# A change to a kernel

A Trainium2 kernel in raw Bass. Each change is traced through the code before it is run; then its result is given, and at the end why.

## The inputs

From the reference program:

~~~python
kernel_name = 'mk_xattn_ffn_d1_seqx_r4_4917d7'
~~~

The reference program's inputs, by name, type and shape:

~~~text
x: float32 [16, 256, 256]
ctx_768: float32 [16, 256, 192]
L0_xattn_w_q: float32 [256, 1024]
L0_xattn_w_k: float32 [192, 1024]
L0_xattn_w_v: float32 [192, 1024]
L0_xattn_w_o: float32 [1024, 256]
L0_xattn_b_o: float32 [256]
L0_ffn_router_w: float32 [256, 8]
L0_ffn_router_b: float32 [8]
L0_ffn_w1: float32 [8, 256, 1024]
L0_ffn_b1: float32 [8, 1024]
L0_ffn_w2: float32 [8, 1024, 256]
L0_ffn_b2: float32 [8, 256]
~~~

## The kernel

This version passes the check below. Parts that the changes do not touch are left out, as marked.

~~~python
from contextlib import ExitStack
import concourse.bass as bass
from concourse import mybir
F32 = mybir.dt.float32
F32R = mybir.dt.float32r
BF16 = mybir.dt.bfloat16
I32 = mybir.dt.int32
ALU = mybir.AluOpType
ACT = mybir.ActivationFunctionType
AX = mybir.AxisListType
P = 128
B, S, D = 16, 256, 256
CD = 192
HD = 64
INNER = 1024
PAIRS = INNER // P
ST = S // P
DC = D // P
NE, HID = 8, 1024
HC = HID // P
N = B * S
CAP = -(-N * 5 // (NE * 4))
ET = CAP // P
EPS = 1e-5
SCALE = HD ** -0.5
BIG = 65536.0
ID, GATE = D, D + 1
ROW = D + 1 + NE
HALF = CAP // 2
PERIODS = B * PAIRS // 2
PER_B = PAIRS // 2
UNITS = 4
XRING = 4
TURNS = -(-ET // 2)
TURN_AFTER = (3, 5, 7)
WSPLITS = 4
SPLITS = [(0, 0, 256), (1, 0, 256), (0, 256, 512), (1, 256, 512), (0, 512, 1024), (1, 512, 1024)]
VSPLITS = [(2, 0, 512), (2, 512, 1024), (3, 0, 512), (3, 512, 1024)]
assert CAP == ET * P and CAP % 2 == 0 and HALF <= 512
def timeline():
    def steps(names, n):
        return [(name, n) for name in names.split()]
    xt, q, k = "xt xt_hi xt_lo", "q q_hi q_lo", "k k_hi k_lo"
    half = ("inv0 norm0 norm1", "inv1 norm2 norm3")
    pv = "pv a_hi a_lo"
    out = steps("ln1_stats ln1_root ctx ln1", 0) + steps("split_hi split_lo", 0) + steps("split_hi split_lo", 1)
    out += [("warm", 28), *steps(xt, 0), ("warm", 8)]
    out += steps("split_hi split_lo", 2) + steps("split_hi split_lo", 3) + steps(q, 0) + steps(k, 0)
    out += [*steps("q q_hi", 1), ("vsplit", 0), ("ctx", 1), *steps("scores max0 max1 exp0", 0), ("q_lo", 1),
            *steps("max2 max3", 0), ("split_hi", 4), *steps(k, 1), ("exp1", 0), ("split_lo", 4),
            *steps("exp2 exp3 v v_sb", 0), ("split_hi", 5), *steps(half[0], 0)]
    for m in range(1, PERIODS - 2):
        b, r = divmod(m, PER_B)
        out += steps("scores max0 max1 exp0 exp1", m)
        if r == 1 and 3 <= b:
            out += [("rank", b - 3)]
        if r == 1 and 2 <= b:
            out += [("x2add", ST * (b - 2) + 1)]
        out += [("split_lo", 5)] if m == 1 else []
        out += steps("max2 max3", m)
        out += steps(pv, m - 2) if m >= 2 else []
        if 3 <= b:
            out += {0: [("bias", b - 3)], 2: [("slot", b - 3)]}.get(r, [])
        if r == 1 and 2 <= b:
            out += steps("ln2_stats ln2_root", b - 2) + steps(q, m + 1) + steps(half[1], m - 1)
        else:
            out += steps(half[1], m - 1) + (steps("ln1_stats ln1_root", 1) if m == 1 else []) + steps(q, m + 1)
        if 3 <= b:
            out += {0: [("shift", b - 3)], 2: [("keys", b - 3)]}.get(r, [])
        out += steps("turn0 copy0", m - 1) + [("exp2", m)] + steps(k, m + 1) + steps(half[0], m)
        out += steps("turn1 copy1", m - 1) + steps("exp3 v", m)
        if r == 0 and b + 1 < B:
            out += [("ctx", b + 1)]
        out += {1: [("vsplit", 1)], 2: [("ln1", 1), ("constants", 0)], 3: [("residual", 0), ("residual", 1)],
                4: [("vsplit", 2)], 5: [("vsplit", 3)]}.get(m, [])
        if 3 <= b:
            out += {0: steps("gate_exp gate", b - 3), 3: steps("pick scatter", b - 3)}.get(r, [])
        if r == 1 and 2 <= b:
            out += [("ln2", b - 2)]
        if r == 3 and b + 2 < B:
            out += [("ln1", b + 2), ("residual", b + 2)]
        out += [*steps("turn2 copy2", m - 1), ("v_sb", m)]
        if r == (1 if b else 2) and b + 1 < B:
            out += steps(xt, b + 1)
        if r == 2 and 2 <= b:
            out += steps("x2t x2t_sb", b - 2)
        if r == 2 and b + 2 < B:
            out += steps("ln1_stats ln1_root", b + 2)
        if r == 2 and 1 <= b:
            out += steps("o x2add", ST * (b - 1))
        if r == 0 and 2 <= b:
            out += [("o", ST * (b - 2) + 1)]
        if r == 3 and 2 <= b:
            out += [("logits", b - 2)]
        out += steps("turn3 copy3", m - 1)
        if r == 1 and 3 <= b:
            out += [("pos", b - 3)]
    c, d, e, m = B - 3, B - 2, B - 1, PERIODS - 2
    out += [*steps("scores max0 max1 exp0 exp1 max2 max3", m), *steps(pv, m - 2), ("slot", c - 1),
            *steps(half[1], m - 1), *steps(q, m + 1), ("keys", c - 1), *steps("turn0 copy0", m - 1), ("exp2", m),
            *steps(k, m + 1), *steps("x2t x2t_sb", c), *steps(half[0], m), *steps("turn1 copy1", m - 1),
            *steps("exp3 v", m), *steps("logits bias shift", c), *steps(half[1], m), *steps("turn2 copy2", m - 1),
            ("v_sb", m), *steps("o", ST * d), *steps("gate_exp gate", c), ("w_hi", 0), ("w_hi", 1),
            ("x2add", ST * d), ("rank", c), *steps("turn3 copy3", m - 1)]
    m += 1
    out += [("w_lo", 0), ("w_lo", 1), *steps("scores max0 max1 exp0 exp1 max2 max3", m), ("pv", m - 2), ("pos", c),
            ("a_hi", m - 2), *steps("turn0 copy0", m - 1), ("exp2", m), *steps("pick scatter", c - 1),
            ("a_lo", m - 2), *steps("turn1 copy1", m - 1), ("exp3", m), *steps(half[0], m),
            *steps("turn2 copy2", m - 1), *steps("turn3 copy3", m - 1), *steps("v v_sb", m), *steps("slot keys", c),
            *steps("turn0 copy0", m), *steps("turn1 copy1", m), *steps(half[1], m), ("o", ST * d + 1),
            ("pick", c), ("x2add", ST * d + 1), *steps("ln2_stats ln2_root", d), *steps(pv, m - 1),
            *steps("turn2 copy2", m), *steps("turn3 copy3", m), *steps(pv, m), ("ln2", d),
            ("w_hi", 2), ("w_hi", 3), *steps("o x2add", ST * e), *steps("o x2add", ST * e + 1),
            *steps("ln2_stats ln2_root", e), ("scatter", c), *steps("x2t x2t_sb logits", d), ("warm", 14),
            *steps("bias shift gate_exp gate", d), ("ln2", e), ("rank", d), *steps("x2t x2t_sb", e),
            *steps("pos slot keys", d), ("logits", e), ("warm", 18), *steps("bias shift gate_exp", e),
            *steps("pick scatter", d), *steps("gate rank pos slot keys pick scatter", e),
            ("w_lo", 2), ("w_lo", 3), ("warm", 90)]
    assert len(set(out)) == len(out)
    return out
def w_piece(w, cut):
    n = w.shape[1] // (WSPLITS // 2)
    return w[:, cut * n:(cut + 1) * n, :]
TIMELINE = timeline()
WORK_BANKS = 3
TURN_BANK = (4, 0, 1, 4)
WORKS = [(s, n) for s, n in TIMELINE if s in ("xt", "q", "k", "v", "pv", "o", "x2t", "logits", "pos")]
WORK_READ = {"xt": "xt_lo", "q": "q_lo", "k": "k_lo", "v": "v_sb", "pv": "a_lo", "o": "x2", "x2t": "x2t_sb",
             "logits": "biased", "pos": "slots"}
def build(nc, x, ctxt, wq, wk, wv, wo, bo, rw, rb, w1, b1, w2, b2, out):
    es = ExitStack()
    with es:
        sems = {}
        def sem(name):
            if name not in sems:
                sems[name] = es.enter_context(nc.semaphore("s_" + name))
            return sems[name]
        def sb(stack, name, shape, dt=F32):
            return stack.enter_context(nc.sbuf_tensor(name, [P, *shape], dt))
        psum = es.enter_context(nc.psum_tensor("psum", [P, 8, 512], F32))
        table = nc.dram_tensor("slot_table", [NE * CAP, ROW], F32, kind="Internal").ap()
        ident = sb(es, "ident", [P])
# ... lines 143 to 161 left out
        probt = sb(rest, "probt", [2, UNITS, ST, S])
# ... lines 163 to 171 left out
        x2t = sb(rest, "x2t", [DC, S])
        bo_all = sb(rest, "bo_all", [D])
        rwt = sb(rest, "rwt", [DC, NE])
# ... lines 175 to 193 left out
        rank, slot, valid, lowkey, highkey = (sb(rest, n, [ST, NE])
                                              for n in ("rank", "slot", "valid", "lowkey", "highkey"))
        chosen = sb(rest, "chosen", [ST, NE], BF16)
        before = sb(rest, "before", [NE], BF16)
        pick, same = (sb(rest, n, [2, ST]) for n in ("pick", "same"))
# ... lines 199 to 220 left out
        def piece(which, lo, hi, place):
            if which == 3:
                half, part = lo // 512, slice(lo // P, hi // P)
                return wo_raw[:, half, :, :], woh[:, part, :], wol[:, part, :]
            return (place.rearrange("p (k n) -> p k n", k=2), (wqh, wkh, wvh)[which][:, :, lo:hi],
                    (wql, wkl, wvl)[which][:, :, lo:hi])
        def pieces(at):
            return piece(*SPLITS[at], raw[at])
        def vpieces(at):
            return piece(*VSPLITS[at], vraw[at % 2])
        out_rows = out
        block = es.enter_context(nc.Block())
        def all_scattered(eng):
            for r in range(3):
                eng.wait_ge(sem(f"scatter{r}"), 16 * 2 * ST * ((B + 2 - r) // 3))
        def all_stored(eng):
            eng.wait_ge(sem("spare_clear"), 16)
            for r in range(2):
                eng.wait_ge(sem(f"x2_out{r}"), 16 * B // 2)
        def rows_ready(eng, e, u):
            if e == 0:
                eng.wait_ge(sem(f"rows_first{u}"), 16)
            else:
                eng.wait_ge(sem(f"rows_in{e % 2}"), 16 * ((e + 1) // 2))
        @block.sync
        def _(sp):
            def load_x(b):
                if b >= XRING:
                    sp.wait_ge(sem("x2"), ST * (b - XRING + 1))
                sp.dma_start(xin[:, b % XRING, :, :], x[b].rearrange("(t p) d -> p t d", p=P))\
                  .then_inc(sem(f"x_in{b % XRING}"), 16)
            def load_ctx(b):
                if b >= 2:
                    sp.wait_ge(sem("ctx"), b - 1)
                cols = slice(b * S, (b + 1) * S)
                sp.dma_start(c0[:, b % 2, :], ctxt[0:P, cols]).then_inc(sem(f"ctx_in{b % 2}"), 16)
                for h in range(2):
                    sp.dma_start(c1[h * HD:(h + 1) * HD, b % 2, :], ctxt[P:CD, cols])\
                      .then_inc(sem(f"ctx_in{b % 2}"), 16)
            def load_piece(which, lo, hi, dst, done):
                w = (wq, wk, wv, wo)[which]
                if which == 0:
                    sp.dma_start(dst, w[:, lo:hi].rearrange("(k p) n -> p k n", p=P)).then_inc(sem(done), 16)
                elif which == 3:
                    sp.dma_start(dst, w[lo:hi, :].rearrange("(k p) n -> p k n", p=P)).then_inc(sem(done), 16)
                else:
                    sp.dma_start(dst[:, 0, :], w[0:P, lo:hi]).then_inc(sem(done), 16)
                    for h in range(2):
                        sp.dma_start(dst[h * HD:(h + 1) * HD, 1, :], w[P:CD, lo:hi]).then_inc(sem(done), 16)
            def load_split(at):
                load_piece(*SPLITS[at], pieces(at)[0], f"w_in{at}")
            def load_vsplit(at):
                load_piece(*VSPLITS[at], vpieces(at)[0], f"v_in{at}")
# ... lines 274 to 299 left out
            def load_w(e):
                if e >= 1:
                    sp.wait_ge(sem("wsplit_hi"), WSPLITS * e)
                    sp.wait_ge(sem("wsplit_lo"), WSPLITS * e)
                sp.dma_start(w1r[:, :, :], w1[e].rearrange("(k p) n -> p k n", p=P)).then_inc(sem("w1_in"), 16)
                sp.dma_start(w2r[:, :, :], w2[e].rearrange("(k p) n -> p k n", p=P)).then_inc(sem("w2_in"), 16)
# ... lines 306 to 342 left out
        def _(pool):
            done = [0]
            def link(ins):
                done[0] += 1
                ins.then_inc(sem("pool"), 1)
                pool.wait_ge(sem("pool"), done[0])
            def link_as(name, ins):
                ins.then_inc(sem(name), 1)
                told[name] = told.get(name, 0) + 1
                pool.wait_ge(sem(name), told[name])
# ... lines 353 to 380 left out
            def vsplit(w):
                pool.wait_ge(sem(f"v_in{w}"), 48 if VSPLITS[w][0] == 2 else 16)
                whole, head, rest_ = vpieces(w)
                link(pool.tensor_copy(head, whole))
                pool.tensor_tensor(rest_, whole, head.bitcast(F32), ALU.subtract).then_inc(sem("vsplit"), 1)
            def split_w(piece):
                part, cut = divmod(piece, WSPLITS // 2)
                pool.wait_ge(sem("wsplit_hi"), piece + 1)
                pool.tensor_tensor(w_piece((w1l, w2l)[part][0], cut), w_piece((w1r, w2r)[part], cut),
                                   w_piece((w1h, w2h)[part][0], cut).bitcast(F32), ALU.subtract)\
                    .then_inc(sem("wsplit_lo"), 1)
            def residual(b):
                pool.wait_ge(sem("const_in"), 48)
                pool.wait_ge(sem("ln1"), b + 1)
                for t in range(ST):
                    link_as("residual", pool.tensor_tensor(xin[:, b % XRING, t, :], xin[:, b % XRING, t, :],
                                                           bo_all[:, :], ALU.add))
# ... lines 398 to 413 left out
            def slots(b):
                if b == 0:
                    pool.wait_ge(sem("table_clear"), 16 * NE)
                pool.wait_ge(sem("picks"), b + 1)
                for k in range(2):
                    for t in range(ST):
                        pool.indirect_dma_start(
                            out=table, out_offset=bass.IndirectOffsetOnAxis(ap=picki[:, b % 3, k, t:t + 1], axis=0),
                            in_=row[:, b % 3, t, :], in_offset=None, bounds_check=NE * CAP - 1,
                            oob_is_err=False).then_inc(sem(f"scatter{b % 3}"), 16)
            moving = []
            for stage, n in TIMELINE:
                if moving and stage in ("ctx", "ln1_root", "ln2_root", "vsplit", "constants", "residual", "w_lo"):
                    for b in moving:
                        pool.wait_ge(sem(f"scatter{b % 3}"), 16 * 2 * ST * (b // 3 + 1))
                    moving.clear()
                if stage == "scatter":
# ... lines 431 to 445 left out
            all_stored(pool)
            for e in range(NE):
                pool.wait_ge(sem("rowi"), e + 1)
                if e >= 1:
                    pool.wait_ge(sem("added"), 16 * ET * e)
                for s in range(ET):
                    pool.wait_ge(sem("y"), ET * e + s + 1)
                    pool.indirect_dma_start(
                        out=out_rows, out_offset=bass.IndirectOffsetOnAxis(ap=rowi[:, e % 2, s:s + 1], axis=0),
                        in_=y[:, e % 2, s, :], in_offset=None, bounds_check=N + CAP - 1, oob_is_err=True,
                        compute_op=ALU.add).then_inc(sem("added"), 16)
        @block.tensor
        def _(pe):
            work = {w: n for n, w in enumerate(WORKS)}
            def bank(stage, n):
                at = work[stage, n]
                if at >= WORK_BANKS:
                    s, m = WORKS[at - WORK_BANKS]
                    pe.wait_ge(sem(WORK_READ[s]), m + 1)
                return psum[:, 5 + at % WORK_BANKS, :]
            def products(dst, terms):
                for j, (lhs, rhs) in enumerate(terms):
                    mm = pe.matmul(dst, lhs, rhs, start=(j == 0), stop=(j == len(terms) - 1))
                return mm
            def warm(at):
                for j in range(at):
                    pe.transpose(psum[:, 4, j % 4 * P:(j % 4 + 1) * P], ident[:, :], ident[:, :])
            def xt(b):
                dst = bank("xt", b)
                pe.wait_ge(sem("ln1"), b + 1)
                for k in range(DC):
                    for t in range(ST):
                        mm = pe.transpose(dst[:, k * S + t * P:k * S + (t + 1) * P],
                                          xn[:, t, k * P:(k + 1) * P], ident[:, :])
                mm.then_inc(sem("xt"), 1)
            def q(n):
                b, dst = n // 4, bank("q", n)
                pe.wait_ge(sem("xt_lo"), b + 1)
                if n <= 2:
                    pe.wait_ge(sem("split_lo"), 2 * n + 1)
                for cc in range(2):
                    cols = slice((n % 4 * 2 + cc) * P, (n % 4 * 2 + cc + 1) * P)
                    mm = products(dst[:, cc * S:(cc + 1) * S],
                                  [(w[:, k, cols], a[:, b % 2, k, :]) for k in range(DC)
                                   for w, a in ((wqh, xth), (wqh, xtl), (wql, xth))])
                mm.then_inc(sem("q"), 1)
            def k(n):
                b, dst = n // 4, bank("k", n)
                pe.wait_ge(sem("ctx"), b + 1)
                if n <= 2:
                    pe.wait_ge(sem("split_lo"), 2 * n + 2)
                for cc in range(2):
                    cols = slice((n % 4 * 2 + cc) * P, (n % 4 * 2 + cc + 1) * P)
                    mm = products(dst[:, cc * S:(cc + 1) * S],
                                  [(wkh[:, 0, cols], c0h[:, b % 2, :]), (wkh[:, 0, cols], c0l[:, b % 2, :]),
                                   (wkl[:, 0, cols], c0h[:, b % 2, :]), (wkh[:, 1, cols], c1s[:, b % 2, :]),
                                   (wkl[:, 1, cols], c1s[:, b % 2, :])])
                mm.then_inc(sem("k"), 1)
            def v_(n):
                b, half, t = n // 4, n % 4 // 2, n % 2
                dst = bank("v", n)
                pe.wait_ge(sem("ctx"), b + 1)
                if n in (0, 2):
                    pe.wait_ge(sem("vsplit"), 1 if n == 0 else 2)
                cols, tt = slice(half * 512, half * 512 + 512), slice(t * P, (t + 1) * P)
                products(dst, [(c0h[:, b % 2, tt], wvh[:, 0, cols]), (c0l[:, b % 2, tt], wvh[:, 0, cols]),
                               (c0h[:, b % 2, tt], wvl[:, 0, cols]), (c1s[:, b % 2, tt], wvh[:, 1, cols]),
                               (c1s[:, b % 2, tt], wvl[:, 1, cols])]).then_inc(sem("v"), 1)
            def scores(m):
                pe.wait_ge(sem("q_lo"), m + 1)
                pe.wait_ge(sem("k_lo"), m + 1)
                terms = ((qh, kh), (qh, kl), (ql, kh))
                if m >= 2:
                    pe.wait_ge(sem("probt"), UNITS * (m - 2) + 3)
                for cc in range(2):
                    if m >= 1:
                        pe.wait_ge(sem("exp"), UNITS * (m - 1) + 2 * (cc + 1))
                    for qb in range(ST):
                        cols = slice(qb * P, (qb + 1) * P)
                        for j, (a, w) in enumerate(terms):
                            for h in range(2):
# ... lines 527 to 529 left out
                                if qb == ST - 1 and j == len(terms) - 1:
                                    mm.then_inc(sem("scores"), 1)
            def turn(m, u):
                if u == 0 and m >= 1:
                    pe.wait_ge(sem("probt"), UNITS * m)
                if u in (1, 2) and m + 1 < PERIODS:
                    pe.wait_ge(sem("exp"), UNITS * (m + 1) + u)
                if u == 3:
                    pe.wait_ge(sem("probt"), UNITS * m + 1)
                pe.wait_ge(sem("norm"), UNITS * m + u + 1)
                for qb in range(ST):
                    for kb in range(ST):
                        mm = pe.transpose(psum[:, TURN_BANK[u], kb * S + qb * P:kb * S + (qb + 1) * P],
                                          prob[:, m % 2, u, qb, kb * P:(kb + 1) * P], ident[:, :])
                mm.then_inc(sem("turn"), 1)
            def pv(m):
                b, c = divmod(2 * m, PAIRS)
                dst = bank("pv", m)
                pe.wait_ge(sem("v_sb"), 4 * b + (2 if c < PAIRS // 2 else 4))
                pe.wait_ge(sem("probt"), UNITS * (m + 1))
                for cc in range(2):
                    for kb in range(ST):
                        for h in range(2):
                            cols = slice((2 * (c + cc) + h) * HD, (2 * (c + cc) + h + 1) * HD)
                            mm = pe.matmul(dst[h * HD:(h + 1) * HD, cc * S:(cc + 1) * S], v[:, b % 2, kb, cols],
                                           probt[:, m % 2, 2 * cc + h, kb, :], start=(kb == 0), stop=(kb == ST - 1))
                mm.then_inc(sem("pv"), 1)
            def o(n):
                b, t = divmod(n, ST)
                dst, tt = bank("o", n), slice(t * P, (t + 1) * P)
                pe.wait_ge(sem("a_lo"), PER_B * (b + 1) - 1)
                if n == 0:
                    pe.wait_ge(sem("vsplit"), 4)
                for c in range(PAIRS):
                    if c == PAIRS - 2:
                        pe.wait_ge(sem("a_lo"), PER_B * (b + 1))
                    for j, (a, w) in enumerate(((ah, woh), (ah, wol), (al, woh))):
                        mm = pe.matmul(dst[:, 0:D], a[:, b % 2, c, tt], w[:, c, :], start=(c == 0 and j == 0),
                                       stop=(c == PAIRS - 1 and j == 2))
                mm.then_inc(sem("o"), 1)
            def x2t_(b):
                dst = bank("x2t", b)
                pe.wait_ge(sem("ln2"), b + 1)
                for k in range(DC):
                    for t in range(ST):
                        mm = pe.transpose(dst[:, k * S + t * P:k * S + (t + 1) * P],
                                          row[:, b % 3, t, k * P:(k + 1) * P], ident[:, :])
                mm.then_inc(sem("x2t"), 1)
            def logits(b):
                dst = bank("logits", b)
                pe.wait_ge(sem("x2t_sb"), b + 1)
                for t in range(ST):
                    mm = products(dst[:, t * NE:(t + 1) * NE],
                                  [(x2t[:, k, t * P:(t + 1) * P], rwt[:, k, :]) for k in range(DC)])
                mm.then_inc(sem("logits"), 1)
            def pos(b):
                dst = bank("pos", b)
                pe.wait_ge(sem("chosen"), b + 1)
                products(dst[:, 0:NE], [(upto[:, :], chosen[:, 0, :]), (ones[:, :], before[:, :])])
                products(dst[:, NE:2 * NE], [(upto[:, :], chosen[:, 1, :]), (ones[:, :], chosen[:, 0, :]),
                                             (ones[:, :], before[:, :])]).then_inc(sem("pos"), 1)
            pe.wait_ge(sem("ident"), 1)
            steps = dict(warm=warm, xt=xt, q=q, k=k, v=v_, scores=scores, pv=pv, o=o, x2t=x2t_, logits=logits, pos=pos,
                         turn0=lambda m: turn(m, 0), turn1=lambda m: turn(m, 1), turn2=lambda m: turn(m, 2),
                         turn3=lambda m: turn(m, 3))
            for stage, n in TIMELINE:
                if stage in steps:
                    steps[stage](n)
            def turn_rows(e, u):
                rows_ready(pe, e, u)
                at = TURNS * e + u
                if at >= 2:
                    pe.wait_ge(sem("buf_lo"), at - 1)
                for s in range(2 * u, min(2 * u + 2, ET)):
                    for kk in range(DC):
                        col = (s - 2 * u) * D + kk * P
                        mm = pe.transpose(psum[:, 6 + at % 2, col:col + P],
                                          rows[:, e % 2, s, kk * P:(kk + 1) * P], ident[:, :])
                mm.then_inc(sem("turn_rows"), 1)
            def up(e):
                r = e % 2
                pe.wait_ge(sem("buf_lo"), TURNS * (e + 1) - (e == 0))
                pe.wait_ge(sem("wsplit_lo"), WSPLITS * e + WSPLITS // 2)
                for j in range(HC):
# ... lines 614 to 617 left out
                    for half in range(2):
# ... lines 619 to 621 left out
                        mm = products(psum[:, 2 * (at % 2) + half, 0:HALF],
                                      [(w[:, kk, cols], a[:, r, kk, hs]) for kk in range(DC)
                                       for w, a in ((w1h[r], bufh), (w1h[r], bufl), (w1l[r], bufh))])
                    mm.then_inc(sem("up"), 1)
                    if e + 1 < NE and j in TURN_AFTER:
                        turn_rows(e + 1, TURN_AFTER.index(j))
            def down(e):
                r = e % 2
                pe.wait_ge(sem("wsplit_lo"), WSPLITS * (e + 1))
                for s in range(ET):
# ... lines 632 to 636 left out
                    for j in range(HC):
                        if s == 0:
                            pe.wait_ge(sem("hid_lo"), HC * e + j + 1)
                        for m, (a, w) in enumerate(((hidh, w2h[r]), (hidh, w2l[r]), (hidl, w2h[r]))):
                            mm = pe.matmul(dst, a[:, j, ss], w[:, j, :], start=(j == 0 and m == 0),
                                           stop=(j == HC - 1 and m == 2))
                    mm.then_inc(sem("down"), 1)
            pe.wait_ge(sem("slots"), B)
            for u in range(TURNS):
                turn_rows(0, u)
            for e in range(NE):
                up(e)
                down(e)
        @block.scalar
        def _(act):
            copy = lambda dst, src, **kw: act.activation(dst, src, ACT.Copy, **kw)
            def work_bank(stage, n):
                return psum[:, 5 + WORKS.index((stage, n)) % WORK_BANKS, :]
            def split(w):
                act.wait_ge(sem(f"w_in{w}"), 48 if SPLITS[w][0] in (1, 2) else 16)
                whole, head, _ = pieces(w)
                copy(head, whole).then_inc(sem("split_hi"), 1)
            def xt(b):
                act.wait_ge(sem("xt"), b + 1)
                if b >= 2:
                    act.wait_ge(sem("q"), 4 * (b - 1))
                copy(xth[:, b % 2, :, :], work_bank("xt", b).rearrange("p (k s) -> p k s", k=DC))\
                    .then_inc(sem("xt_hi"), 1)
            def q(n):
                act.wait_ge(sem("q"), n + 1)
                if n >= 2:
                    act.wait_ge(sem("scores"), 4 * (n - 1))
                copy(qh[:, n % 2, :, :], work_bank("q", n).rearrange("p (c s) -> p c s", c=2), scale=SCALE)\
                    .then_inc(sem("q_hi"), 1)
            def k(n):
                act.wait_ge(sem("k"), n + 1)
                if n >= 2:
                    act.wait_ge(sem("scores"), 4 * (n - 1))
                copy(kh[:, n % 2, :, :], work_bank("k", n).rearrange("p (c s) -> p c s", c=2))\
                    .then_inc(sem("k_hi"), 1)
            def v_(n):
                b, half, t = n // 4, n % 4 // 2, n % 2
                act.wait_ge(sem("v"), n + 1)
                if n <= 4:
                    act.wait_ge(sem("split_lo"), (1, 2, 3, 4, 6)[n])
                if n == 5:
                    act.wait_ge(sem("vsplit"), 2)
                if b >= 2:
                    act.wait_ge(sem("pv"), PER_B * (b - 1))
                copy(v[:, b % 2, t, half * 512:half * 512 + 512], work_bank("v", n)).then_inc(sem("v_sb"), 1)
            def exps(m, u):
                act.wait_ge(sem("max"), UNITS * m + u + 1)
                if m == 1 and u == 0:
                    act.wait_ge(sem("vsplit"), 1)
                if m >= 2:
                    act.wait_ge(sem("turn"), UNITS * (m - 2) + u + 1)
                for qb in range(ST):
                    last = act.activation(prob[:, m % 2, u, qb, :], psum[:, u, qb * S:(qb + 1) * S], ACT.Exp,
                                          bias=negmax[:, m % 2, u, qb:qb + 1],
                                          accum_out=total[:, m % 2, u, qb:qb + 1])
                last.then_inc(sem("exp"), 1)
            def turn(m, u):
                act.wait_ge(sem("turn"), UNITS * m + u + 1)
                if m == 1 and u == 0:
                    act.wait_ge(sem("split_lo"), 5)
                if m >= 2:
                    act.wait_ge(sem("pv"), m - 1)
                copy(probt[:, m % 2, u, :, :], psum[:, TURN_BANK[u], :].rearrange("p (k s) -> p k s", k=ST))\
                    .then_inc(sem("probt"), 1)
            def pv(m):
                b, c = divmod(2 * m, PAIRS)
                act.wait_ge(sem("pv"), m + 1)
                if m == PER_B:
                    act.wait_ge(sem("vsplit"), 4)
                if b >= 2:
                    act.wait_ge(sem("o"), ST * (b - 1))
                copy(ah[:, b % 2, c:c + 2, :], work_bank("pv", m).rearrange("p (c s) -> p c s", c=2))\
                    .then_inc(sem("a_hi"), 1)
            def x2t_(b):
                act.wait_ge(sem("x2t"), b + 1)
                if b >= 1:
                    act.wait_ge(sem("logits"), b)
                copy(x2t[:, :, :], work_bank("x2t", b).rearrange("p (k s) -> p k s", k=DC))\
                    .then_inc(sem("x2t_sb"), 1)
            def gate(b):
                act.wait_ge(sem("shifted"), b + 1)
                act.activation(lexp[:, :, :], logit[:, :, :], ACT.Exp).then_inc(sem("gate_exp"), 1)
            def split_w(e, piece):
                r, part, cut = e % 2, *divmod(piece, WSPLITS // 2)
                if e == 0:
                    act.wait_ge(sem(("k", "v")[part]), (PERIODS, 4 * B)[part])
                act.wait_ge(sem(("w1_in", "w2_in")[part]), 16 * (e + 1))
                if e >= 2:
                    act.wait_ge(sem("down"), ET * (e - 1))
                if e == 1 and piece == 0:
                    act.wait_ge(sem("slots"), B)
                    all_scattered(act)
                    all_stored(act)
                copy(w_piece((w1h, w2h)[part][r], cut), w_piece((w1r, w2r)[part], cut))\
                    .then_inc(sem("wsplit_hi"), 1)
# ... lines 737 to 757 left out
            for e in range(NE):
                for j in range(HC):
# ... lines 760 to 763 left out
                    act.activation(hid[:, at % 2, :].rearrange("p (a s) -> p a s", a=2),
                                   psum[:, 2 * (at % 2):2 * (at % 2) + 2, 0:HALF], ACT.Gelu,
                                   bias=b1t[:, e, j:j + 1]).then_inc(sem("gelu"), 1)
                    if e + 1 < NE and j in TURN_AFTER:
                        turn_rows(e + 1, TURN_AFTER.index(j))
                if e + 1 < NE:
                    for piece in range(WSPLITS):
                        split_w(e + 1, piece)
        @block.vector
        def _(dve):
            done = [0]
            def link(ins):
                done[0] += 1
                ins.then_inc(sem("dve"), 1)
                dve.wait_ge(sem("dve"), done[0])
            def work_bank(stage, n):
                return psum[:, 5 + WORKS.index((stage, n)) % WORK_BANKS, :]
            def rest_of(dst, whole, head):
                return dve.tensor_tensor(dst, whole, head.bitcast(F32), ALU.subtract)
            def ln_stats(which, n, src):
                if n >= 1:
                    dve.wait_ge(sem(f"{which}_rstd"), n)
                for t in range(ST):
                    last = dve.bn_stats(stats[:, t, :], src(t))
                link(last)
                for t in range(ST):
                    last = dve.bn_aggr(mean_var[which][:, t, :], stats[:, t, :])
                last.then_inc(sem(f"{which}_var"), 1)
            def ln_apply(which, n, src, dst):
                dve.wait_ge(sem(f"{which}_rstd"), n + 1)
                for t in range(ST):
                    last = dve.tensor_scalar(dst(t), src(t), mean_var[which][:, t, 0:1], rstd[which][:, t:t + 1],
                                             ALU.subtract, ALU.mult)
                last.then_inc(sem(which), 1)
            def split(w):
                dve.wait_ge(sem("split_hi"), w + 1)
                whole, head, rest_ = pieces(w)
                rest_of(rest_, whole, head).then_inc(sem("split_lo"), 1)
            def ln1_stats(b):
                dve.wait_ge(sem(f"x_in{b % XRING}"), 16 * (b // XRING + 1))
                ln_stats("ln1", b, lambda t: xin[:, b % XRING, t, :])
            def ln1(b):
                if b >= 1:
                    dve.wait_ge(sem("xt"), b)
                ln_apply("ln1", b, lambda t: xin[:, b % XRING, t, :], lambda t: xn[:, t, :])
            def xt(b):
                dve.wait_ge(sem("xt_hi"), b + 1)
                rest_of(xtl[:, b % 2, :, :], work_bank("xt", b).rearrange("p (k s) -> p k s", k=DC),
                        xth[:, b % 2, :, :]).then_inc(sem("xt_lo"), 1)
            def q(n):
                dve.wait_ge(sem("q_hi"), n + 1)
                dve.scalar_tensor_tensor(ql[:, n % 2, :, :], work_bank("q", n).rearrange("p (c s) -> p c s", c=2),
                                         SCALE, qh[:, n % 2, :, :].bitcast(F32), ALU.mult, ALU.subtract)\
                   .then_inc(sem("q_lo"), 1)
            def k(n):
                dve.wait_ge(sem("k_hi"), n + 1)
                rest_of(kl[:, n % 2, :, :], work_bank("k", n).rearrange("p (c s) -> p c s", c=2),
                        kh[:, n % 2, :, :]).then_inc(sem("k_lo"), 1)
            def maxima(m, u):
                dve.wait_ge(sem("scores"), UNITS * m + u + 1)
                dve.tensor_reduce(negmax[:, m % 2, u, :], psum[:, u, :].rearrange("p (q s) -> p q s", q=ST),
                                  AX.X, ALU.max, negate=True).then_inc(sem("max"), 1)
            def inverse(m, half):
                dve.wait_ge(sem("exp"), UNITS * m + 2 * (half + 1))
                dve.reciprocal(invtot[:, m % 2, 2 * half:2 * half + 2, :], total[:, m % 2, 2 * half:2 * half + 2, :])\
                   .then_inc(sem("inv"), 1)
            def norm(m, u):
                dve.wait_ge(sem("inv"), 2 * m + u // 2 + 1)
                for qb in range(ST):
                    last = dve.tensor_scalar(prob[:, m % 2, u, qb, :], prob[:, m % 2, u, qb, :],
                                             invtot[:, m % 2, u, qb:qb + 1], None, ALU.mult)
                last.then_inc(sem("norm"), 1)
            def pv(m):
                b, c = divmod(2 * m, PAIRS)
                dve.wait_ge(sem("a_hi"), m + 1)
                if m == PER_B:
                    dve.wait_ge(sem("table_clear"), 16 * NE)
                    dve.wait_ge(sem("spare_clear"), 16)
                rest_of(al[:, b % 2, c:c + 2, :], work_bank("pv", m).rearrange("p (c s) -> p c s", c=2),
                        ah[:, b % 2, c:c + 2, :]).then_inc(sem("a_lo"), 1)
            def o(n):
                b, t = divmod(n, ST)
                dve.wait_ge(sem("o"), n + 1)
                if t == 0:
                    dve.wait_ge(sem("residual"), ST * (b + 1))
                    if b >= 2:
                        dve.wait_ge(sem(f"x2_out{b % 2}"), 16 * (b // 2))
                dve.tensor_tensor(x2[:, b % 2, t, :], work_bank("o", n)[:, 0:D], xin[:, b % XRING, t, :], ALU.add)\
                   .then_inc(sem("x2"), 1)
            def ln2_stats(b):
                dve.wait_ge(sem("x2"), ST * (b + 1))
                ln_stats("ln2", b, lambda t: x2[:, b % 2, t, :])
            def ln2(b):
                if b >= 3:
                    dve.wait_ge(sem(f"scatter{b % 3}"), 16 * 2 * ST * (b // 3))
                ln_apply("ln2", b, lambda t: x2[:, b % 2, t, :], lambda t: row[:, b % 3, t, 0:D])
            def bias(b):
                dve.wait_ge(sem("logits"), b + 1)
                if b == 0:
                    dve.wait_ge(sem("const_in"), 48)
                dve.tensor_tensor(logit[:, :, :], work_bank("logits", b)[:, 0:ST * NE]
                                  .rearrange("p (t e) -> p t e", t=ST),
                                  rb_all[:, :].unsqueeze(1).to_broadcast([P, ST, NE]), ALU.add)\
                   .then_inc(sem("biased"), 1)
            def shift(b):
                dve.wait_ge(sem("biased"), b + 1)
                link(dve.tensor_reduce(lmax[:, :], logit[:, :, :], AX.X, ALU.max))
                dve.tensor_tensor(logit[:, :, :], logit[:, :, :], lmax[:, :].unsqueeze(2).to_broadcast([P, ST, NE]),
                                  ALU.subtract).then_inc(sem("shifted"), 1)
            def gate(b):
                dve.wait_ge(sem("gate_exp"), b + 1)
                link(dve.tensor_reduce(lsum[:, :], lexp[:, :, :], AX.X, ALU.add))
                link(dve.reciprocal(linv[:, :], lsum[:, :]))
# ... lines 877 to 885 left out
            def rank_(b):
                shape = [P, ST, NE, NE]
                dve.wait_ge(sem("compared"), b + 1)
                link(dve.tensor_tensor(equal[:, :, :, :], equal[:, :, :, :],
                                       lower[:, :, :].unsqueeze(1).to_broadcast(shape), ALU.mult))
                link(dve.tensor_tensor(above[:, :, :, :], above[:, :, :, :], equal[:, :, :, :], ALU.add))
                link(dve.tensor_reduce(rank[:, :, :], above[:, :, :, :], AX.X, ALU.add))
                dve.tensor_scalar(chosen[:, :, :], rank[:, :, :], 2.0, None, ALU.is_lt).then_inc(sem("chosen"), 1)
            def slot_(b):
                dve.wait_ge(sem("pos"), b + 1)
                count = work_bank("pos", b)[:, 0:ST * NE].rearrange("p (t e) -> p t e", t=ST)
                dve.tensor_tensor(slot[:, :, :], count, slot0[:, :].unsqueeze(1).to_broadcast([P, ST, NE]), ALU.add)
                dve.scalar_tensor_tensor(valid[:, :, :], count, float(CAP), chosen[:, :, :], ALU.is_le, ALU.mult)\
                   .then_inc(sem("slots"), 1)
            def keys(b):
                dve.wait_ge(sem("slots"), b + 1)
                for t in range(ST if b + 1 < B else 0):
                    link(dve.tensor_tensor(before[:, :], before[:, :], chosen[:, t, :], ALU.add))
                dve.tensor_tensor(row[:, b % 3, :, GATE:ROW], gates[:, :, :], valid[:, :, :], ALU.mult)
                dve.tensor_scalar(row[:, b % 3, :, ID], tok[:, :], float(b * S), None, ALU.add)
                dve.scalar_tensor_tensor(lowkey[:, :, :], slot[:, :, :], -BIG, valid[:, :, :], ALU.add, ALU.mult)
                dve.scalar_tensor_tensor(highkey[:, :, :], slot[:, :, :], 1.0, valid[:, :, :], ALU.add, ALU.mult)\
                   .then_inc(sem("keys"), 1)
            def pick_(b):
                dve.wait_ge(sem("keys"), b + 1)
                if b >= 3:
                    dve.wait_ge(sem(f"scatter{b % 3}"), 16 * 2 * ST * (b // 3))
                dve.tensor_reduce(pick[:, 0, :], lowkey[:, :, :], AX.X, ALU.min)
                link(dve.tensor_reduce(pick[:, 1, :], highkey[:, :, :], AX.X, ALU.max))
                dve.tensor_scalar(pick[:, 0, :], pick[:, 0, :], BIG, None, ALU.add)
                link(dve.tensor_scalar(pick[:, 1, :], pick[:, 1, :], -1.0, None, ALU.add))
                link(dve.tensor_tensor(same[:, 0, :], pick[:, 1, :], pick[:, 0, :], ALU.is_le))
                link(dve.scalar_tensor_tensor(pick[:, 1, :], same[:, 0, :], BIG, pick[:, 1, :], ALU.mult, ALU.add))
                dve.tensor_copy(picki[:, b % 3, :, :], pick[:, :, :]).then_inc(sem("picks"), 1)
            def split_w(e, piece):
                r, part, cut = e % 2, *divmod(piece, WSPLITS // 2)
                dve.wait_ge(sem("wsplit_hi"), WSPLITS * e + piece + 1)
                rest_of(w_piece((w1l, w2l)[part][r], cut), w_piece((w1r, w2r)[part], cut),
                        w_piece((w1h, w2h)[part][r], cut)).then_inc(sem("wsplit_lo"), 1)
            steps = dict(split_lo=split, ln1=ln1, xt_lo=xt, q_lo=q, k_lo=k, max0=lambda m: maxima(m, 0), max1=lambda m: maxima(m, 1),
                         max2=lambda m: maxima(m, 2), max3=lambda m: maxima(m, 3), a_lo=pv, x2add=o,
                         inv0=lambda m: inverse(m, 0), inv1=lambda m: inverse(m, 1),
                         norm0=lambda m: norm(m, 0), norm1=lambda m: norm(m, 1), norm2=lambda m: norm(m, 2),
                         norm3=lambda m: norm(m, 3),
                         ln1_stats=ln1_stats, ln2_stats=ln2_stats, ln2=ln2, bias=bias, shift=shift, gate=gate, rank=rank_, slot=slot_, keys=keys, pick=pick_)
            for stage, n in TIMELINE:
                if stage in steps:
                    steps[stage](n)
            def turn_rows(e, u):
                at, s0, s1 = TURNS * e + u, 2 * u, min(2 * u + 2, ET)
                dve.wait_ge(sem("buf_hi"), at + 1)
                src = psum[:, 6 + at % 2, :].rearrange("p (s k c) -> p k s c", k=DC, c=P)
                for kk in range(DC):
                    part = lambda a: a[:, e % 2, kk, s0 * P:s1 * P].rearrange("p (s c) -> p s c", c=P)
                    last = rest_of(part(bufl), src[:, kk, 0:s1 - s0, :], part(bufh))
                last.then_inc(sem("buf_lo"), 1)
            def row_numbers(e):
                for u in range(TURNS):
                    rows_ready(dve, e, u)
                if e >= 2:
                    dve.wait_ge(sem("added"), 16 * ET * (e - 1))
                dve.tensor_copy(rowi[:, e % 2, :], rows[:, e % 2, :, ID]).then_inc(sem("rowi"), 1)
            def split_hid(at):
                j = at % HC
                dve.wait_ge(sem("gelu"), at + 1)
                if j == 0 and at:
                    dve.wait_ge(sem("down"), ET * (at // HC))
                dve.tensor_copy(hidh[:, j, :], hid[:, at % 2, :]).then_inc(sem("hid_hi"), 1)
                dve.wait_ge(sem("hid_hi"), at + 1)
                rest_of(hidl[:, j, :], hid[:, at % 2, :], hidh[:, j, :]).then_inc(sem("hid_lo"), 1)
            def weigh(e, s):
                dve.wait_ge(sem("down"), ET * e + s + 1)
                if e >= 2 and s == 0:
                    dve.wait_ge(sem("added"), 16 * ET * (e - 1))
                link(dve.tensor_tensor(y[:, e % 2, s, :], psum[:, 4 + (ET * e + s) % 2, 0:D], b2_all[:, e, :], ALU.add))
                dve.tensor_scalar(y[:, e % 2, s, :], y[:, e % 2, s, :], rows[:, e % 2, s, GATE + e:GATE + e + 1],
                                  None, ALU.mult).then_inc(sem("y"), 1)
# ... lines 963 to 976 left out
def kernel(x, ctx_768, L0_xattn_w_q, L0_xattn_w_k, L0_xattn_w_v, L0_xattn_w_o, L0_xattn_b_o,
# ... lines 978 to 991 left out
    for name, a in ins.items():
        a = np.ascontiguousarray(a)
        arrays[f"in_{name}"] = a
        args.append(nc.dram_tensor(f"in_{name}", a.shape, F32, kind="ExternalInput").ap())
    args.append(nc.dram_tensor("out_rows", (N + CAP, D), F32, kind="ExternalOutput").ap())
# ... lines 997 to 1000 left out
~~~

## The check

Each version is built for the chip and then run in the instruction-level simulator with its race detector on. The run must end, and the outputs must be finite and agree with the reference within bounds. A version can fail by a data race, a semaphore race, a deadlock, NaN or inf, wrong values, a read of memory that it has not written, or a refusal by the build. The simulator fills memory that was never written with NaN and refuses most reads of bytes that still belong to an earlier tile. The race detector takes semaphore waits and drains, with what follows from them, as order. Queue order serves between TensorE's matmuls and transposes, except in the row-tile case below; on another engine it does not order a compute instruction's write after an earlier compute instruction's read, whatever the distance. It also counts as data races, when nothing orders them, two engines on one PSUM bank and 32-partition quadrant, reads included; two matmuls from different row tiles of one tiling mode into one bank and quadrant; and two Pool instructions in which different Q7 cores both read or both write the same 16 partitions, the cores being counted from each operand's start partition. A wait on an engine's compute instruction covers its earlier compute instructions. Most reads of SBUF or PSUM bytes last written under another tensor's name are refused, padding included.

## Change 1, to the kernel above

~~~diff
--- before.py
+++ after.py
@@ -59,6 +59,8 @@
         out += [("split_lo", 5)] if m == 1 else []
         out += steps("max2 max3", m)
         out += steps(pv, m - 2) if m >= 2 else []
+        if r == 3 and 2 <= b:
+            out += [("logits", b - 2)]
         if 3 <= b:
             out += {0: [("bias", b - 3)], 2: [("slot", b - 3)]}.get(r, [])
         if r == 1 and 2 <= b:
@@ -90,8 +92,6 @@
             out += steps("o x2add", ST * (b - 1))
         if r == 0 and 2 <= b:
             out += [("o", ST * (b - 2) + 1)]
-        if r == 3 and 2 <= b:
-            out += [("logits", b - 2)]
         out += steps("turn3 copy3", m - 1)
         if r == 1 and 3 <= b:
             out += [("pos", b - 3)]
@@ -99,23 +99,23 @@
     out += [*steps("scores max0 max1 exp0 exp1 max2 max3", m), *steps(pv, m - 2), ("slot", c - 1),
             *steps(half[1], m - 1), *steps(q, m + 1), ("keys", c - 1), *steps("turn0 copy0", m - 1), ("exp2", m),
             *steps(k, m + 1), *steps("x2t x2t_sb", c), *steps(half[0], m), *steps("turn1 copy1", m - 1),
-            *steps("exp3 v", m), *steps("logits bias shift", c), *steps(half[1], m), *steps("turn2 copy2", m - 1),
-            ("v_sb", m), *steps("o", ST * d), *steps("gate_exp gate", c), ("w_hi", 0), ("w_hi", 1),
-            ("x2add", ST * d), ("rank", c), *steps("turn3 copy3", m - 1)]
+            *steps("exp3 v", m), *steps(half[1], m), *steps("turn2 copy2", m - 1),
+            ("v_sb", m), ("o", ST * d), *steps("pick scatter", c - 1), ("w_hi", 0), ("w_hi", 1),
+            ("x2add", ST * d), *steps("turn3 copy3", m - 1)]
     m += 1
-    out += [("w_lo", 0), ("w_lo", 1), *steps("scores max0 max1 exp0 exp1 max2 max3", m), ("pv", m - 2), ("pos", c),
-            ("a_hi", m - 2), *steps("turn0 copy0", m - 1), ("exp2", m), *steps("pick scatter", c - 1),
-            ("a_lo", m - 2), *steps("turn1 copy1", m - 1), ("exp3", m), *steps(half[0], m),
-            *steps("turn2 copy2", m - 1), *steps("turn3 copy3", m - 1), *steps("v v_sb", m), *steps("slot keys", c),
-            *steps("turn0 copy0", m), *steps("turn1 copy1", m), *steps(half[1], m), ("o", ST * d + 1),
-            ("pick", c), ("x2add", ST * d + 1), *steps("ln2_stats ln2_root", d), *steps(pv, m - 1),
-            *steps("turn2 copy2", m), *steps("turn3 copy3", m), *steps(pv, m), ("ln2", d),
-            ("w_hi", 2), ("w_hi", 3), *steps("o x2add", ST * e), *steps("o x2add", ST * e + 1),
-            *steps("ln2_stats ln2_root", e), ("scatter", c), *steps("x2t x2t_sb logits", d), ("warm", 14),
-            *steps("bias shift gate_exp gate", d), ("ln2", e), ("rank", d), *steps("x2t x2t_sb", e),
-            *steps("pos slot keys", d), ("logits", e), ("warm", 18), *steps("bias shift gate_exp", e),
-            *steps("pick scatter", d), *steps("gate rank pos slot keys pick scatter", e),
-            ("w_lo", 2), ("w_lo", 3), ("warm", 90)]
+    out += [*steps("scores max0 max1 exp0 exp1 max2 max3", m), *steps("pv a_hi", m - 2), ("logits", c),
+            *steps("turn0 copy0", m - 1), ("exp2", m), ("a_lo", m - 2), *steps("turn1 copy1", m - 1), ("bias", c),
+            ("exp3", m), ("shift", c), *steps(half[0], m), *steps("turn2 copy2", m - 1), *steps("turn3 copy3", m - 1),
+            ("gate_exp", c), *steps("v v_sb", m), *steps(half[1], m), *steps("gate rank", c), ("o", ST * d + 1),
+            ("pos", c), *steps("turn0 copy0", m), *steps("turn1 copy1", m), ("slot", c), ("x2add", ST * d + 1),
+            *steps("ln2_stats ln2_root", d), *steps(pv, m - 1), *steps("turn2 copy2", m), *steps("turn3 copy3", m),
+            ("o_most", ST * e), *steps("keys pick scatter", c), ("w_rest", 0), ("ln2", d), *steps("pv a_hi", m),
+            *steps("x2t x2t_sb", d), ("a_lo", m), ("o_most", ST * e + 1), ("w_rest", 1), ("logits", d),
+            ("w_hi", 2), ("w_hi", 3), ("bias", d), ("o", ST * e), ("shift", d), ("o", ST * e + 1), ("gate_exp", d),
+            ("x2add", ST * e), ("x2add", ST * e + 1), *steps("ln2_stats ln2_root", e), *steps("gate rank", d),
+            ("pos", d), ("warm", 14), ("ln2", e), *steps("slot", d), *steps("x2t x2t_sb", e), *steps("keys pick scatter", d),
+            ("logits", e), ("warm", 18), *steps("bias shift gate_exp", e),
+            *steps("gate rank pos slot keys pick scatter", e), ("w_lo", 2), ("w_lo", 3), ("warm", 90)]
     assert len(set(out)) == len(out)
     return out
 def w_piece(w, cut):
@@ -124,7 +124,11 @@
 TIMELINE = timeline()
 WORK_BANKS = 3
 TURN_BANK = (4, 0, 1, 4)
-WORKS = [(s, n) for s, n in TIMELINE if s in ("xt", "q", "k", "v", "pv", "o", "x2t", "logits", "pos")]
+APART = {("x2t", B - 2): 2, ("logits", B - 2): 3, ("x2t", B - 1): 0, ("logits", B - 1): 1}
+WORKS = [(s.removesuffix("_most"), n) for s, n in TIMELINE
+         if s in ("xt", "q", "k", "v", "pv", "o_most", "x2t", "logits", "pos")
+         or s == "o" and n < ST * (B - 1)]
+WORKS = [w for w in WORKS if w not in APART]
 WORK_READ = {"xt": "xt_lo", "q": "q_lo", "k": "k_lo", "v": "v_sb", "pv": "a_lo", "o": "x2", "x2t": "x2t_sb",
              "logits": "biased", "pos": "slots"}
 def build(nc, x, ctxt, wq, wk, wv, wo, bo, rw, rb, w1, b1, w2, b2, out):
@@ -458,6 +462,10 @@
         def _(pe):
             work = {w: n for n, w in enumerate(WORKS)}
             def bank(stage, n):
+                if (stage, n) in APART:
+                    pe.wait_ge(sem("exp"), UNITS * PERIODS)
+                    pe.wait_ge(sem("probt"), UNITS * PERIODS - 1)
+                    return psum[:, APART[stage, n], :]
                 at = work[stage, n]
                 if at >= WORK_BANKS:
                     s, m = WORKS[at - WORK_BANKS]
@@ -554,19 +562,26 @@
                             mm = pe.matmul(dst[h * HD:(h + 1) * HD, cc * S:(cc + 1) * S], v[:, b % 2, kb, cols],
                                            probt[:, m % 2, 2 * cc + h, kb, :], start=(kb == 0), stop=(kb == ST - 1))
                 mm.then_inc(sem("pv"), 1)
-            def o(n):
+            def o(n, chunks=range(PAIRS)):
                 b, t = divmod(n, ST)
-                dst, tt = bank("o", n), slice(t * P, (t + 1) * P)
-                pe.wait_ge(sem("a_lo"), PER_B * (b + 1) - 1)
+                dst = bank("o", n) if chunks[0] == 0 else psum[:, 5 + work["o", n] % WORK_BANKS, :]
+                tt = slice(t * P, (t + 1) * P)
+                if chunks[0] == 0:
+                    pe.wait_ge(sem("a_lo"), PER_B * (b + 1) - 1)
                 if n == 0:
                     pe.wait_ge(sem("vsplit"), 4)
-                for c in range(PAIRS):
+                for c in chunks:
                     if c == PAIRS - 2:
                         pe.wait_ge(sem("a_lo"), PER_B * (b + 1))
                     for j, (a, w) in enumerate(((ah, woh), (ah, wol), (al, woh))):
                         mm = pe.matmul(dst[:, 0:D], a[:, b % 2, c, tt], w[:, c, :], start=(c == 0 and j == 0),
                                        stop=(c == PAIRS - 1 and j == 2))
-                mm.then_inc(sem("o"), 1)
+                if chunks[-1] == PAIRS - 1:
+                    mm.then_inc(sem("o"), 1)
+            def o_most(n):
+                o(n, range(PAIRS - 2))
+            def o_(n):
+                o(n, range(PAIRS - 2, PAIRS) if n >= ST * (B - 1) else range(PAIRS))
             def x2t_(b):
                 dst = bank("x2t", b)
                 pe.wait_ge(sem("ln2"), b + 1)
@@ -579,8 +594,11 @@
                 dst = bank("logits", b)
                 pe.wait_ge(sem("x2t_sb"), b + 1)
                 for t in range(ST):
-                    mm = products(dst[:, t * NE:(t + 1) * NE],
-                                  [(x2t[:, k, t * P:(t + 1) * P], rwt[:, k, :]) for k in range(DC)])
+                    for k in range(DC):
+                        for h in range(2):
+                            r = slice(h * HD, (h + 1) * HD)
+                            mm = pe.matmul(dst[r, t * NE:(t + 1) * NE], x2t[:, k, t * P + h * HD:t * P + (h + 1) * HD],
+                                           rwt[:, k, :], start=(k == 0), stop=(k == DC - 1))
                 mm.then_inc(sem("logits"), 1)
             def pos(b):
                 dst = bank("pos", b)
@@ -589,7 +607,7 @@
                 products(dst[:, NE:2 * NE], [(upto[:, :], chosen[:, 1, :]), (ones[:, :], chosen[:, 0, :]),
                                              (ones[:, :], before[:, :])]).then_inc(sem("pos"), 1)
             pe.wait_ge(sem("ident"), 1)
-            steps = dict(warm=warm, xt=xt, q=q, k=k, v=v_, scores=scores, pv=pv, o=o, x2t=x2t_, logits=logits, pos=pos,
+            steps = dict(warm=warm, xt=xt, q=q, k=k, v=v_, scores=scores, pv=pv, o=o_, o_most=o_most, x2t=x2t_, logits=logits, pos=pos,
                          turn0=lambda m: turn(m, 0), turn1=lambda m: turn(m, 1), turn2=lambda m: turn(m, 2),
                          turn3=lambda m: turn(m, 3))
             for stage, n in TIMELINE:
@@ -651,6 +669,8 @@
         def _(act):
             copy = lambda dst, src, **kw: act.activation(dst, src, ACT.Copy, **kw)
             def work_bank(stage, n):
+                if (stage, n) in APART:
+                    return psum[:, APART[stage, n], :]
                 return psum[:, 5 + WORKS.index((stage, n)) % WORK_BANKS, :]
             def split(w):
                 act.wait_ge(sem(f"w_in{w}"), 48 if SPLITS[w][0] in (1, 2) else 16)
@@ -777,6 +797,8 @@
                 ins.then_inc(sem("dve"), 1)
                 dve.wait_ge(sem("dve"), done[0])
             def work_bank(stage, n):
+                if (stage, n) in APART:
+                    return psum[:, APART[stage, n], :]
                 return psum[:, 5 + WORKS.index((stage, n)) % WORK_BANKS, :]
             def rest_of(dst, whole, head):
                 return dve.tensor_tensor(dst, whole, head.bitcast(F32), ALU.subtract)
@@ -922,7 +944,7 @@
                 dve.wait_ge(sem("wsplit_hi"), WSPLITS * e + piece + 1)
                 rest_of(w_piece((w1l, w2l)[part][r], cut), w_piece((w1r, w2r)[part], cut),
                         w_piece((w1h, w2h)[part][r], cut)).then_inc(sem("wsplit_lo"), 1)
-            steps = dict(split_lo=split, ln1=ln1, xt_lo=xt, q_lo=q, k_lo=k, max0=lambda m: maxima(m, 0), max1=lambda m: maxima(m, 1),
+            steps = dict(split_lo=split, ln1=ln1, xt_lo=xt, w_rest=lambda piece: split_w(0, piece), q_lo=q, k_lo=k, max0=lambda m: maxima(m, 0), max1=lambda m: maxima(m, 1),
                          max2=lambda m: maxima(m, 2), max3=lambda m: maxima(m, 3), a_lo=pv, x2add=o,
                          inv0=lambda m: inverse(m, 0), inv1=lambda m: inverse(m, 1),
                          norm0=lambda m: norm(m, 0), norm1=lambda m: norm(m, 1), norm2=lambda m: norm(m, 2),
~~~

### Trace

1. The diff, in order.
- Loop part of `timeline()`: `("logits", b - 2)` at `r == 3` moves from near the end of the iteration to just after `steps(pv, m - 2)`.
- Tail of `timeline()`: periods 62 and 63 are reordered, with new stages `o_most` and `w_rest`.
- `APART` puts x2t/logits of batches 14 and 15 in banks 2, 3, 0, 1. `WORKS` drops them and counts `o_most` as the place of o(30) and o(31).
- PE `bank`: two waits for `APART` works.
- PE `o`: split into chunks 0..5 and 6..7 for n >= 30.
- PE `logits`: two 64-column matmuls per k, at output partitions 0 and 64.
- PE `steps`: `o_` and `o_most`.
- ACT and DVE `work_bank`: `APART` lookup.
- DVE `steps`: `w_rest` calls `split_w(0, piece)`.

2. Constants: B=16, PAIRS=8, PERIODS=64, PER_B=4, UNITS=4, WORK_BANKS=3. The loop runs m=1..61. Banks 5, 6, 7 form a ring over `WORKS`. The work at index `at` waits on the reader of `WORKS[at - 3]`: `pe.wait_ge(sem(WORK_READ[s]), m + 1)`. For logits that semaphore is `biased`.

3. Does the moved logits stage alter who waits for whom? The first trip is m=11 (b=2, r=3), which issues logits(0). In the old order, the PE works of m=11 were pv(9), q(12), k(12), v(11), logits(0). The next iteration gave pv(10), q(13), k(13). The third work after logits(0) was k(13), which waited for `biased >= 1`. On DVE, bias(0) stands in m=12 after a_lo(10) and needs nothing from k(13). That order closes.

4. In the new order, m=11 has scores(11), maxima, pv(9), logits(0), then `half[1]`, q(12), turn0, k(12), turn1, `exp3 v` with v(11). No other entry of `WORKS` falls between: at r=3 the remaining additions are pick/scatter (only for b >= 3), ln1 and residual, which are not works. With logits(0) at index L, q(12) is L+1, k(12) is L+2 and v(11) is L+3. So `bank("v", 11)` executes `pe.wait_ge(sem("biased"), 1)`.

5. Can `biased` reach 1 by then? Its increment is in DVE's `bias`: `.then_inc(sem("biased"), 1)`. The stage is placed by `if 3 <= b: out += {0: [("bias", b - 3)], ...}`, so bias(0) belongs to b=3, r=0, which is m=12. The diff leaves this line alone. In m=12 the timeline puts `scores max0 max1 exp0 exp1` and `max2 max3` before bias. DVE walks `TIMELINE` in order, so it must pass max0(12) first: `dve.wait_ge(sem("scores"), UNITS * m + u + 1)`, that is 49.

6. `scores` rises by four per period: 48 after scores(11). The value 49 needs PE's scores(12). PE walks the same timeline and reaches scores(12) only after v(11). The cycle is therefore: PE v(11) waits for biased 1; DVE bias(0) sits behind max0(12), which waits for scores 49; PE scores(12) sits behind v(11). A blocked wait holds all later entries of its own program.

7. Could logits(0) itself stop earlier? Just before it come x2t(0) and o(2) at the end of m=10, then pv(9). So L-3 is x2t(0), whose reader `x2t_sb` is in m=10. It also waits for `x2t_sb >= 1`, which is the same event. This passes, and the machine reaches v(11). The left-out part of `scores` holds the matmul and cannot move the stage's place in `TIMELINE`.

8. A later trip, m=59 (b=14, r=3), gives logits(12), q(60), k(60), v(59). v(59) needs `biased >= 13`, while bias(12) stands in m=60 behind max0(60). The pattern is the same on every batch from 0 to 12, with no path around it. The first occurrence decides.

9. Are the apart banks safe? `exp >= 256` means all exps, and with them the maxima, are done on banks 0 to 3. `probt >= 255` means the copies of units 0, 1, 2 of period 63 are done, which frees banks 0 and 1. Unit 3 uses bank 4. Before `up(0)`, PE waits for `slots >= 16`, which covers DVE's bias(15) on bank 1, and logits(15) had waited for ACT's x2t_sb. This closes.

10. Does the split accumulation survive? o_most(30) at ring index a is followed by pv(63), o_most(31), then pos(14) at a+3, on the same bank. pos(14) waits for `x2 >= 31`, met after o(30) has finished and been added. No `start=True` strikes that bank in between. Chunks 0..5 need `a_lo >= 63`, and chunks 6 and 7 wait for 64. This closes.

11. Are the new logits matmuls well formed? Each half writes partitions 0..63 or 64..127, whole quadrants. By the Trainium skill's page on PSUM, `first_mm` clears only the bank and quadrants written, so the h=1 start does not disturb h=0. The t=1 start comes after the t=0 group is complete. Both halves use all 128 rows, so no different row tiles are involved.

12. `w_rest` 0 and 1 on DVE wait for `wsplit_hi` 1 and 2, whose `w_hi` stages come earlier. The pool's `w_lo` 2 and 3 follow in the tail. Both increment `wsplit_lo`, so whether those increments are ordered matters only if the tail is reached. It lies far behind period 11.

13. Weighing: the tail, the apart banks and the split accumulation hold up where traced. The loop hunk closes a wait cycle at m=11 on every schedule: v(11) for biased, bias(0) behind max0(12), scores(12) behind v(11). The forecast is that the run stops there, before any output is compared.

Verdict before the run: it deadlocks (chance of passing: 3 in 100).

### Result

The version deadlocked.

~~~text
DeadlockException: Deadlock detected!
simulate(): machine quiescent with 15 timeline(s) still parked — deadlock:
  Core 0: PE waits for DVE, DVE waits for PE.
  Core 0: PE is stuck at I-2755 (EventSemaphore, just before kernel.py:476): s_biased (Sem172) is 0 and must be >= 1. DVE I-14722 (TensorTensor, kernel.py:886) would add 1, but comes 6 instructions after I-14711, where DVE is stuck; 15 more instructions would add to it.
~~~

## Trying a fix

Step 6 found it: the stuck PE wait for s_biased >= 1 is v(11) recycling the bank of logits(0), while DVE sits at max0(12) before bias(0). The repair must put each bias before its period's v, as the tail does for batch 13, keeping logits early.

~~~diff
--- before.py
+++ after.py
@@ -63,5 +63,5 @@
             out += [("logits", b - 2)]
         if 3 <= b:
-            out += {0: [("bias", b - 3)], 2: [("slot", b - 3)]}.get(r, [])
+            out += {2: [("slot", b - 3)]}.get(r, [])
         if r == 1 and 2 <= b:
             out += steps("ln2_stats ln2_root", b - 2) + steps(q, m + 1) + steps(half[1], m - 1)
@@ -71,5 +71,8 @@
             out += {0: [("shift", b - 3)], 2: [("keys", b - 3)]}.get(r, [])
         out += steps("turn0 copy0", m - 1) + [("exp2", m)] + steps(k, m + 1) + steps(half[0], m)
-        out += steps("turn1 copy1", m - 1) + steps("exp3 v", m)
+        out += steps("turn1 copy1", m - 1)
+        if r == 3 and 2 <= b:
+            out += [("bias", b - 2)]
+        out += steps("exp3 v", m)
         if r == 0 and b + 1 < B:
             out += [("ctx", b + 1)]
~~~

bias(0) now precedes v(11) and, of PE's works, waits only for logits(0), so the cycle opens; the same holds through bias(12) in period 59. Overwriting logit earlier is ordered, since gate and rank of the previous batch have already waited for gate_exp and compared. The remaining risk is the reordered tail: its bank ring, the apart banks and the wsplit_lo increments close on the printed lines, but left-out Pool and ACT code could hide a second fault. Chance of passing: 82 in 100.

The patched version passed the check.

The run confirms that the wait cycle is gone, and that the reordered tail passes with it; it was not run on a chip, and no hunk was tested alone. The patch cures the fault, adds no semaphore wait and keeps logits early, but gives up bias's place in the next period. "must put each bias before its period's v" is too strict: any DVE place after that batch's `logits` and before the next period's `max0` opens the cycle.

## Why change 1 failed

The rule comes from the code: each of PE, ACT, DVE and Pool walks `TIMELINE` in order, and a work on the three-bank ring waits for the reader of the work three places before it. That reader's stage must therefore stand, on its own engine, before anything that needs the later work or a stage behind that work on the waiting engine.

In the first kernel logits(0) stood after v(11), so the work that reused its bank was k(13). On PE that comes after scores(12) and pv(10), the stages of period 12 that DVE's maxima and a_lo(10), which stand before bias(0), need. The same semaphore waits would hang a chip (not run).

The trace in hindsight. The forecast was right, by the real cause. Steps 4 to 6 decided it, and they hold.

Step 12 left the order of the `wsplit_lo` increments open. The patched version keeps `w_rest` and ran without a semaphore race. The likely order is DVE's pick(15), after `w_rest`, then Pool's scatter wait on `picks`, then `w_lo` 2 and 3; part of Pool's loop is left out. The apart banks and the split o of steps 9 and 10 also stand in the patched version.

To carry over. When a stage that takes a slot in a ring of banks is moved in a shared timeline, recount which work comes one ring length later, and check that the stage releasing the slot stands in its own engine's order before anything that needs that later work or a stage behind it on the waiting engine.
